# A change to a kernel

A Trainium2 kernel in raw Bass. Each change is traced through the code before it is run; then its result is given, and at the end why.

## The inputs

From the reference program:

~~~python
kernel_name = 'mk_seq_preln_d1_jaxref_r4_29c9e0'
_drawn_inputs = setup_inputs
def setup_inputs(seed: int=0):
    np.random.seed(seed)
    _w = jnp.asarray
    def _L0_attn_setup():
        import jax, jax.numpy as jnp
        import numpy as np
        NUM_HEADS = 16
        def _l2_normalize_complex(z):
            n = jnp.sqrt(jnp.sum(jnp.abs(z) ** 2, axis=-1, keepdims=True))
            return z / n
        key = jax.random.key(seed)
        k1, k2, k3, k4 = jax.random.split(key, 4)
        B, S, D = (4, 1024, 512)
        scale = 1.0 / np.sqrt(D)
        return {'x': jax.random.normal(k1, (B, S, D), dtype=jnp.float32), 'W_q': jax.random.normal(k2, (D, D), dtype=jnp.float32) * scale, 'W_kv': jax.random.normal(k3, (D, D), dtype=jnp.float32) * scale, 'W_o': jax.random.normal(k4, (D, D), dtype=jnp.float32) * scale}
    _L0_attn_in = _L0_attn_setup()
    def _L0_ffn_setup():
        import jax, jax.numpy as jnp
        import numpy as np
        B, S, H, I = (1, 64, 512, 1536)
        def _quantized_matmul(x, w, scale):
            wq = w.astype(jnp.float8_e4m3fn).astype(x.dtype)
            y = jnp.einsum('bsi,io->bso', x, wq)
            return y * scale
        key = jax.random.key(seed)
        ks = jax.random.split(key, 7)
        return {'x': jax.random.normal(ks[0], (B, S, H), dtype=jnp.float32), 'gate_w': jax.random.normal(ks[1], (H, I), dtype=jnp.float32) * 0.02, 'up_w': jax.random.normal(ks[2], (H, I), dtype=jnp.float32) * 0.02, 'down_w': jax.random.normal(ks[3], (I, H), dtype=jnp.float32) * 0.02, 'gate_scale': jax.random.uniform(ks[4], (I,), dtype=jnp.float32, minval=0.5, maxval=1.5), 'up_scale': jax.random.uniform(ks[5], (I,), dtype=jnp.float32, minval=0.5, maxval=1.5), 'down_scale': jax.random.uniform(ks[6], (H,), dtype=jnp.float32, minval=0.5, maxval=1.5)}
    _L0_ffn_in = _L0_ffn_setup()
    _d = {'L0_attn_x': _L0_attn_in['x'], 'L0_attn_W_q': _L0_attn_in['W_q'], 'L0_attn_W_kv': _L0_attn_in['W_kv'], 'L0_attn_W_o': _L0_attn_in['W_o'], 'L0_ffn_gate_w': _L0_ffn_in['gate_w'], 'L0_ffn_up_w': _L0_ffn_in['up_w'], 'L0_ffn_down_w': _L0_ffn_in['down_w'], 'L0_ffn_gate_scale': _L0_ffn_in['gate_scale'], 'L0_ffn_up_scale': _L0_ffn_in['up_scale'], 'L0_ffn_down_scale': _L0_ffn_in['down_scale']}
    _x0 = _d['L0_attn_x']
    _d['L0_attn_x'] = jax.random.normal(jax.random.fold_in(jax.random.key(seed), 1), (4, 512, 512), dtype=_x0.dtype)
    del _x0
    return _d
def setup_inputs(seed=0):
    import zlib
    import numpy as np
    out = dict(_drawn_inputs(seed))
    spreads = {}
    factors = {}
    for name, (base, spread) in spreads.items():
        noise = np.random.default_rng([zlib.crc32(name.encode()), seed]).standard_normal(out[name].shape)
        drawn = base * np.exp(spread * noise) if base else spread * noise
        out[name] = jnp.asarray(drawn.astype(out[name].dtype))
    for name, factor in factors.items():
        out[name] = (out[name] * factor).astype(out[name].dtype)
    return out
~~~

## The kernel

This version passes the check below. Parts that the changes do not touch are left out, as marked.

~~~python
import numpy as np
import concourse.bass as bass
from concourse import mybir
from contextlib import ExitStack
F32 = mybir.dt.float32
F32R = mybir.dt.float32r
F16 = mybir.dt.float16
F8 = mybir.dt.float8e4
ALU = mybir.AluOpType
ACT = mybir.ActivationFunctionType
AX = mybir.AxisListType
P = 128
NB = 4
NT = 4
KT = 4
# ... lines 16 to 18 left out
HD = 32
EPS = 1e-5
def constants():
    n = np.arange(HD)[:, None]
    j = np.arange(16)[None, :]
    ang = 2.0 * np.pi * n * j / HD
    alt = np.where(n[:, 0] % 2 == 0, 1.0, -1.0)
    fre, fim = np.sqrt(2.0) * np.cos(ang), -np.sqrt(2.0) * np.sin(ang)
    fre[:, 0], fim[:, 0] = 1.0, alt
    ire, iim = np.cos(ang) / HD, -np.sin(ang) / HD
    ire[:, 0], iim[:, 0] = 1.0 / HD, alt / HD
    fwd = np.zeros((P, P))
    inv = np.zeros((P, P))
    for h in range(4):
# ... lines 33 to 45 stand in the diff
    order = [("heads", 0, g) for g in range(2)] + [("fold", 0, k) for k in range(KT)]
    order += [("qk", 0, 0, 0), ("qk", 0, 1, 0)] + [("heads", 1, g) for g in range(2)]
    order += [("fold", 1, k) for k in range(KT)]
    order += [("qk", 0, t, w) for t in range(NT) for w in range(2) if t > 1 or w > 0]
    order += [("size",)] + [("wo", j) for j in range(KT)] + [("tri", 0, 0), ("tri", 0, 1)]
    order += [("pT", 0, 0), ("tri", 0, 2), ("tri", 0, 3), ("pT", 0, 1), ("o", 0, 0), ("pT", 0, 2), ("o", 0, 1),
# ... lines 52 to 60 stand in the diff
        order += [("o", b, 3)]
    at, before, last = {}, {}, {}
    for n, piece in enumerate(order):
        at[piece] = n % 8 if n < first else n % 2
        before[piece] = last.get(at[piece])
        last[at[piece]] = piece
    leaves = {}
    for n, piece in enumerate(order[:first]):
        leaves[n % 8] = piece
    return at, before, leaves
def build(nc, x, w_q, w_kv, woT, gate_w, up_w, down_w, gs_d, us_d, ds_d, cst_d, cst2_d, id_d, out):
    ctx = ExitStack()
    with ctx:
        def sb(name, shape, dt):
            return ctx.enter_context(nc.sbuf_tensor(name, shape, dt))
        def sem(name):
            return ctx.enter_context(nc.semaphore(name))
        cst = sb("cst", [P, 384], F32)
        gu = sb("gu", [P, 3, 8, 512], F16)
# ... lines 80 to 87 stand in the diff
        ks = sb("ks", [P, 2, NT, 512], F16)
        tu = sb("tu", [P, 2, 512], F32)
        pT = sb("pT", [P, 2, 512], F32R)
        h = sb("h", [P, 3, NT, 512], F32)
        hT = sb("hT", [P, 2, 2, KT, 512], F16)
# ... lines 93 to 96 left out
        zT = sb("zT", [P, NT, 2, 512], F16)
# ... lines 98 to 101 left out
        ones = sb("ones", [P, P], F32)
        size = sb("size", [P, 8], F32)
        half = sb("half", [P, 4, 1024], F8)
        near = sb("near", [P, 2, 1024], F8)
        own = sb("own", [P, 6, 512], F32)
        bst = sb("bst", [P, 8, 6], F32)
        mv1 = sb("mv1", [P, NT, 2], F32)
# ... lines 109 to 112 left out
        E1 = sb("E1", [P, 3, NT], F32)
        sc = sb("sc", [P, NT, 32], F32)
# ... lines 115 to 120 stand in the diff
        cst2 = sl[:, :, :].rearrange("p a n -> p (a n)")[:, 0:384]
        inv = cst2[:, 0:128]
# ... lines 123 to 132 left out
        ba = [bank("ba0"), bank("ba1")] + [bg, bu] + bd
        s_fold, s_qk, s_tri, s_pT, s_o = (sem("pe_" + n) for n in ("fold", "qk", "tri", "pT", "o"))
        s_g, s_u, s_d, s_wohi, s_wolo = (sem("pe_" + n) for n in ("g", "u", "d", "wohi", "wolo"))
        a_wf, a_xh, a_sq, a_cp, a_ks, a_row = (sem("act_" + n) for n in ("wf", "xh", "sq", "cp", "ks", "row"))
        a_ws, a_rt0 = sem("act_ws"), sem("act_rt0")
        s_size, a_size, a_unit, v_size, v_inv, p_ones = (
            sem(n) for n in ("pe_size", "act_size", "act_unit", "dve_size", "dve_inv", "pool_ones"))
        a_pT, a_hT, a_silu, a_fu, a_wohi, a_wolo = (sem("act_" + n) for n in ("pT", "hT", "silu", "fu", "wohi", "wolo"))
        a_rt1, a_rt2, a_tr, a_minus, a_half = (sem("act_" + n) for n in ("rt1", "rt2", "tr", "minus", "half"))
        v_one, v_zero, v_ws, v_head, v_wf = (sem("dve_" + n) for n in ("one", "zero", "ws", "head", "wf"))
        v_r1, v_xn, v_xl, s_heads = sem("dve_r1"), sem("dve_xn"), sem("dve_xl"), sem("pe_heads")
        v_sum, v_mv1, v_n1, v_kn, v_qn, v_T, v_U = (sem("dve_" + n) for n in ("sum", "mv1", "n1", "kn", "qn", "T", "U"))
        v_pT, v_h, v_mv2, v_n2, v_hn, v_hT = (sem("dve_" + n) for n in ("pT", "h", "mv2", "n2", "hn", "hT"))
        v_half = sem("dve_half")
        v_f, v_fu, v_y, v_out, v_near, v_rd = (
            sem("dve_" + n) for n in ("f", "fu", "y", "out", "near", "rd"))
        p_xl, p_carry, p_ks, p_re, p_im, p_z, p_out = (
            sem("pool_" + n) for n in ("xl", "carry", "ks", "re", "im", "z", "out"))
        d_xT = [sem(f"d_xT{t}") for t in range(NT)]
        d_x = [[sem(f"d_x{s}{t}") for t in range(NT)] for s in range(3)]
        d_o = [[sem(f"d_o{s}{t}") for t in range(NT)] for s in range(3)]
        d_w = [sem(f"d_w{n}") for n in range(NPR)]
        d_raw = [[sem(f"d_raw{w}{f}") for f in range(KT)] for w in range(2)]
# ... lines 156 to 161 stand in the diff
            for w, src in ((0, gate_w), (1, up_w)):
                pairs.append((src[P * j:P * j + P, :],
# ... lines 164 to 166 left out
        AT, BEFORE, LEAVES = tenancies()
        places = {"n0": raw[0], "n1": stage, "x2": h[:, 2, :, :], "g1": raw[1], "g2": woR, "e": own}
        def stage_at(n):
            name, half = STAGE[n]
# ... lines 171 to 175 left out
        def part_at(buf, n):
            part = buf[:, n % (4 if buf is half else 2), :]
# ... lines 178 to 182 left out
        def rounded(n):
            return v_rd, n + 1
# ... lines 185 to 188 left out
        def emptied(piece):
            kind, *at = piece
            if kind == "size":
                return v_size, 1
            if kind == "heads":
                return v_head, 3 * (2 * at[0] + at[1]) + 1
            if kind == "fold":
                return v_wf, 4 * at[0] + at[1] + 1
            if kind == "wo":
# ... lines 198 to 203 stand in the diff
        def d_done(n, t):
            if n < NB * NI - 3:
                return 4 * n + t + 1
            return 4 * (NB * NI - 3) + LAST.index((t, n % NI)) + 1
        T_OWN = [False, True, False, True] + [True] * 12
        def pT_at(b, t):
            return zT[:, t, :, :] if b == 0 else z_parts(t)
# ... lines 211 to 223 left out
        def xs_free(e, b, t):
            if 4 * b + t > 1:
                was_b, was_t = divmod(4 * b + t - 2, NT)
                e.wait_ge(d_xT[was_t], 32 * (was_b + 1))
# ... lines 228 to 233 stand in the diff
        SUM = "vavavava"
        def summed(j):
            return (v_ws if SUM[j] == "v" else a_ws), SUM[:j + 1].count(SUM[j])
        def folded(w, k):
            return 7 * w + KT + k
        def raw_rows(j):
            return raw[j // KT][:, j % KT, :]
        def vacant(e, piece):
            if BEFORE[piece] is not None:
                e.wait_ge(*emptied(BEFORE[piece]))
# ... lines 244 to 247 left out
        def pe_heads(e, w, g):
# ... lines 249 to 254 left out
            e.matmul(ba[AT["heads", w, g]][:, 0:2], heads, wsum[:, j:j + 2], start=True, stop=True).then_inc(s_heads, 1)
        def pe_fold(e, w, f):
            j = KT * w + f
            e.wait_ge(v_head, 3 * (j // 2) + 2 + j % 2)
            for k in range(KT):
# ... lines 260 to 263 left out
                if k == KT - 1 or f == KT - 1:
                    m.then_inc(s_fold, 1)
        def pe_qk(e, b, t, w):
            i = AT["qk", b, t, w]
            vacant(e, ("qk", b, t, w))
            for k in range(KT):
                for part_x, part_w in ((0, 0), (0, 1), (1, 0)):
                    if k == 0 and part_x == part_w:
                        e.wait_ge(d_xT[t], 32 * (b + 1))
                    if b == 0 and t == 0 and part_x == part_w:
                        e.wait_ge(v_wf, 4 * w + k + 1)
# ... lines 275 to 280 stand in the diff
            vacant(e, ("tri", b, t))
            e.wait_ge(p_ks, 4 * b + t + 1)
            if b == 0 and t == 0:
                e.wait_ge(a_tr, 1)
            for s in tiles:
                for part in range(2):
                    c = e.matmul(ba[i][:, :], tr16[:, 0 if s == t else 1, :], ks[:, part, s, :],
                                 start=s == tiles[0] and part == 0, stop=s == t and part == 1)
            c.then_inc(s_tri, 1)
        def pe_pT(e, b, t):
            i = AT["pT", b, t]
            vacant(e, ("pT", b, t))
            e.wait_ge(p_z, 4 * b + t + 1)
# ... lines 294 to 298 left out
        def pe_o(e, b, t):
            i = AT["o", b, t]
            src = pT_at(b, t)
# ... lines 302 to 326 left out
        def pe_wo_low(e, j):
# ... lines 328 to 331 left out
            e.matmul(ba[i][:, :], minus[:, :], wo[:, 0, j, :], start=False, stop=True,
                     skip_group_check=True).then_inc(s_wolo, 1)
# ... lines 334 to 380 left out
        def tensor_program(e):
# ... lines 382 to 461 left out
            pe_o(e, 1, 3)
            pe_down(e, 9)
# ... lines 464 to 470 stand in the diff
                    pe_qk(e, nxt, 1, 1)
# ... lines 472 to 480 stand in the diff
                pe_gate_up(e, b, 2)
                if nxt < NB:
# ... lines 483 to 516 left out
        def act_sum_w(e, j):
            e.wait_ge(d_raw[j // KT][j % KT], 16)
            e.activation(tu[:, j // 2 % 2, :], raw_rows(j), ACT.Abs, accum_out=wsum[:, j:j + 1]).then_inc(a_ws, 1)
        def act_root0(e, b, ts):
            piece = roots_of(b, ts[0])
            e.wait_ge(v_r1, 2 * piece + 1)
            e.activation(E1[:, 1, ts[0]:ts[-1] + 1], E1[:, 0, ts[0]:ts[-1] + 1], ACT.Sqrt).then_inc(a_rt0, 1)
        def act_xh(e, b, t):
            e.wait_ge(v_xn, 4 * b + t + 1)
            xs_free(e, b, t)
            e.activation(xs[:, t % 2, 0, :], xn[:, t % 2, :], ACT.Copy).then_inc(a_xh, 1)
        def act_wf(e, w, k):
            e.wait_ge(s_fold, folded(w, k))
            e.activation(wf[:, w, 0, k, :], ba[AT["fold", w, k]][:, :], ACT.Copy).then_inc(a_wf, 1)
        def act_qk(e, b, t, w):
            n = number(b, t, w)
            i = AT["qk", b, t, w]
            e.wait_ge(s_qk, n + 1)
            if n > 1:
                e.wait_ge(v_sum, n - 1)
            if b > 0 and t == 0:
                e.wait_ge(p_z, 4 * b)
            e.activation(tu[:, n % 2, :], ba[i][:, :], ACT.Square).then_inc(a_sq, 1)
            if b > 0:
                if w == 0 and b == 1:
                    e.wait_ge(s_pT, t + 1)
                elif w == 0:
                    e.wait_ge(s_o, 4 * (b - 1) + t + 1)
# ... lines 545 to 550 stand in the diff
            e.activation(Q[:, g, :], S[:, g, :], ACT.Sqrt).then_inc(a_rt1, 1)
        def act_sqrt2(e, b, ts):
# ... lines 553 to 556 left out
        def act_ks(e, b, t):
# ... lines 558 to 565 left out
            if b > 0:
                for part in range(2):
                    e.wait_ge(d_hT[part], 64 * b)
            e.activation(ks[:, 0, t, :], qk[:, t, 1, :], ACT.Copy).then_inc(a_ks, 1)
        def act_row(e, b, t):
# ... lines 571 to 573 left out
            e.activation(qk[96:128, t, 1, :], ba[AT["tri", b, t]][96:128, :], ACT.Copy).then_inc(a_row, 1)
            e.wait_ge(a_row, 3 * (b - 1) + t + 1)
            e.dma_start(qk[0:1, t, 1, :], qk[127:128, t, 1, :]).then_inc(d_carry, 16)
        def act_pT(e, t):
            e.wait_ge(s_pT, t + 1)
            e.activation(pT_at(0, t)[:, 0, :], ba[AT["pT", 0, t]][:, :], ACT.Copy).then_inc(a_pT, 1)
# ... lines 580 to 635 left out
        def scalar_program(e):
# ... lines 637 to 763 left out
            act_xh(e, 2, 1)
            act_fu(e, 10)
            act_xh(e, 2, 2)
# ... lines 767 to 770 left out
            act_hT(e, 1, 2)
            act_hT(e, 1, 3)
# ... lines 773 to 794 stand in the diff
                if nxt < NB:
                    act_row(e, nxt, 0)
                act_silu(e, b * NI + 3)
                if nxt < NB:
                    act_zh(e, nxt, 0)
                act_fu(e, b * NI + 2)
                if nxt < NB:
                    act_ks(e, nxt, 1)
# ... lines 803 to 816 left out
                act_silu(e, b * NI + 6)
                if nxt < NB:
# ... lines 819 to 824 stand in the diff
                if nxt < NB:
                    act_hT(e, nxt, 0)
# ... lines 827 to 832 left out
                    act_hT(e, nxt, 2)
                    act_hT(e, nxt, 3)
# ... lines 835 to 850 stand in the diff
            e.tensor_reduce(wsum[:, j:j + 1], raw_rows(j), AX.X, ALU.add,
                            apply_absolute_value=True).then_inc(v_ws, 1)
        def dve_head(e, w, g):
            j = KT * w + 2 * g
            e.wait_ge(s_heads, 2 * w + g + 1)
            e.reciprocal(per_head[:, j:j + 2], ba[AT["heads", w, g]][:, 0:2]).then_inc(v_head, 1)
            e.wait_ge(v_head, 3 * (2 * w + g) + 1)
            for n in (j, j + 1):
                e.tensor_scalar(fs[:, n, :], fwd, per_head[:, n:n + 1], None, ALU.mult).then_inc(v_head, 1)
        def dve_zero(e):
            e.memset(ks[:, 0, 0, :], 0.0).then_inc(v_zero, 1)
        def dve_wf(e, w, k):
            e.wait_ge(a_wf, 4 * w + k + 1)
            e.tensor_tensor(wf[:, w, 1, k, :], ba[AT["fold", w, k]][:, :], wf[:, w, 0, k, :],
                            ALU.subtract).then_inc(v_wf, 1)
        def dve_round(e, n):
            e.wait_ge(d_w[n], 16)
            e.tensor_scalar(part_at(near, n), stage_at(n), 2.0, -2.0, ALU.min, ALU.max, saturate=False).then_inc(v_near, 1)
            e.wait_ge(*clamped(n))
            e.wait_ge(*halved(n))
            e.scalar_tensor_tensor(out=pairs[n][1], in0=part_at(half, n), scalar=1.0, in1=part_at(near, n),
                                   op0=ALU.max, op1=ALU.mult).then_inc(v_rd, 1)
        def dve_sum(e, b, t, w):
            n = number(b, t, w)
            v = tu[:, n % 2, :].rearrange("p (c j) -> p c j", c=NH)
            e.wait_ge(a_sq, n + 1)
            e.tensor_reduce(S[:, t, NH * w:NH * w + NH], v, AX.X, ALU.add).then_inc(v_sum, 1)
        def dve_stats1(e, b, t):
            e.wait_ge(*x_landed(b, t))
            e.bn_stats(bst[:, t, :], h[:, b % 3, t, :]).then_inc(v_mv1, 1)
            e.wait_ge(v_mv1, 2 * (4 * b + t) + 1)
            e.bn_aggr(mv1[:, t, :], bst[:, t, :]).then_inc(v_mv1, 1)
        def dve_root0_head(e, b, ts):
            g = slice(ts[0], ts[-1] + 1)
            e.wait_ge(v_mv1, 2 * (4 * b + ts[-1]) + 2)
            e.tensor_scalar(E1[:, 0, g], mv1[:, g, 1], EPS, None, ALU.add).then_inc(v_r1, 1)
        def dve_root0_tail(e, b, ts):
            g = slice(ts[0], ts[-1] + 1)
            piece = roots_of(b, ts[0])
            e.wait_ge(a_rt0, piece + 1)
            e.reciprocal(E1[:, 2, g], E1[:, 1, g]).then_inc(v_r1, 1)
        def dve_xn(e, b, t):
            e.wait_ge(v_r1, 2 * roots_of(b, t) + 2)
            if 4 * b + t > 1:
# ... lines 895 to 900 stand in the diff
        def dve_refine(e, sem_, at, e_ap, q_ap, y_ap, a_ap, out_ap):
            e.reciprocal(y_ap, q_ap).then_inc(sem_, 1)
            e.wait_ge(sem_, at + 1)
            e.scalar_tensor_tensor(out=a_ap, in0=y_ap, scalar=-0.5, in1=y_ap, op0=ALU.mult, op1=ALU.mult).then_inc(sem_, 1)
            e.wait_ge(sem_, at + 2)
            e.tensor_tensor(a_ap, a_ap, e_ap, ALU.mult).then_inc(sem_, 1)
            e.wait_ge(sem_, at + 3)
            e.scalar_tensor_tensor(out=out_ap, in0=a_ap, scalar=1.5, in1=y_ap, op0=ALU.add, op1=ALU.mult).then_inc(sem_, 1)
        def dve_norm_tail(e, b, ts):
            g = slice(ts[0], ts[-1] + 1)
            piece = n1_of(b, ts[0])
            e.wait_ge(a_rt1, piece + 1)
            dve_refine(e, v_n1, 4 * piece, S[:, g, :], Q[:, g, :], y0[:, g, :], Q[:, g, :], sc[:, g, :])
        def head_scale(t, w):
# ... lines 915 to 921 stand in the diff
            n = 4 * b + t
            bank_ = ba[AT["tri", b, t]]
            qn, own = qk[:, t, 0, :], T_OWN[n]
            buf = tu if own else ff
            T, U = buf[:, 0, :], buf[:, 1, :]
# ... lines 927 to 930 left out
            if b > 0:
                e.wait_ge(p_z, n)
            elif t > 1:
                e.wait_ge(p_z, t - 1)
            if own:
                e.wait_ge(v_sum, 8 * (b + 1))
            e.tensor_tensor(T, qn, bank_[:, :], ALU.mult).then_inc(v_T, 1)
            (q_re, q_im), (c_re, c_im) = split_parts(qn), split_parts(bank_[:, :])
            u_re, u_im = split_parts(U)
            e.tensor_tensor(u_re, q_re, c_im, ALU.mult).then_inc(v_T, 1)
            e.tensor_tensor(u_im, q_im, c_re, ALU.mult).then_inc(v_U, 1)
        def dve_pT(e, t):
            e.wait_ge(a_pT, t + 1)
            dst = pT_at(0, t)
            e.tensor_tensor(dst[:, 1, :], ba[AT["pT", 0, t]][:, :], dst[:, 0, :], ALU.subtract).then_inc(v_pT, 1)
        def dve_wo_size(e):
            e.wait_ge(s_size, 1)
            e.tensor_reduce(size[:, 4:5], ba[AT["size",]][:, 0:KT], AX.X, ALU.add).then_inc(v_size, 1)
# ... lines 949 to 1033 left out
        def vector_program(e):
# ... lines 1035 to 1207 left out
            dve_xn(e, 2, 3)
# ... lines 1209 to 1211 left out
            dve_fu(e, 11)
            dve_hT(e, 1, 2)
# ... lines 1214 to 1250 stand in the diff
                dve_fu(e, b * NI + 2)
                if nxt < NB:
                    dve_zl(e, nxt, 0)
                    dve_scale(e, nxt, 2, 1)
                dve_f(e, b * NI + 4)
                if nxt < NB:
                    dve_scale(e, nxt, 2, 0)
# ... lines 1258 to 1263 stand in the diff
                dve_f(e, b * NI + 5)
                if nxt < NB:
                    dve_o(e, nxt, 0)
                dve_fu(e, b * NI + 4)
                if nxt < NB:
                    dve_scale(e, nxt, 3, 0)
                dve_f(e, b * NI + 6)
                dve_fu(e, b * NI + 5)
# ... lines 1272 to 1279 stand in the diff
                    dve_o(e, nxt, 3)
                    dve_ln2_head(e, nxt, range(NT))
                dve_fu(e, b * NI + 6)
                if nxt < NB:
                    dve_ln2_tail(e, nxt, range(NT))
                    dve_hn(e, nxt, 0)
# ... lines 1286 to 1304 stand in the diff
                if nxt < NB:
# ... lines 1306 to 1325 stand in the diff
            dve_scale_out(e, NB - 1, 3)
            dve_out(e)
        def pool_ones(e):
            e.memset(ones[:, :], 1.0).then_inc(p_ones, 1)
        def pool_xl(e, b, t):
# ... lines 1331 to 1336 stand in the diff
                e.wait_ge(d_carry, 16 * (3 * (b - 1) + t))
                e.tensor_tensor(qk[0:1, t, 1, :], qk[0:1, t, 1, :], qk[0:1, t - 1, 1, :], ALU.add).then_inc(p_carry, 1)
            e.wait_ge(a_ks, 4 * b + t + 1)
            e.tensor_tensor(ks[:, 1, t, :], qk[:, t, 1, :], ks[:, 0, t, :], ALU.subtract).then_inc(p_ks, 1)
        def pool_product(e, b, t):
            n = 4 * b + t
            buf = tu if T_OWN[n] else ff
            qn = qk[:, t, 0, :]
# ... lines 1345 to 1347 left out
            e.tensor_tensor(q_re, t_re, t_im, ALU.subtract).then_inc(p_re, 1)
            e.tensor_tensor(q_im, u_re, u_im, ALU.add).then_inc(p_im, 1)
            e.wait_ge(p_re, n + 1)
            e.wait_ge(p_im, n + 1)
            e.tensor_copy(slot_0(qn), slot_0(buf[:, 0, :])).then_inc(p_z, 1)
        def pool_out(e, b, t):
            hh = h[:, b % 3, t, :]
            e.wait_ge(v_y, 4 * b + t + 1)
            e.tensor_tensor(hh, y_at(b, t), hh, ALU.add).then_inc(p_out, 1)
        def pool_out_half(e):
            hh = h[:, (NB - 1) % 3, 2, 256:512]
            e.wait_ge(v_y, 4 * (NB - 1) + 3)
            e.tensor_tensor(hh, sl[:, 0, 256:512], hh, ALU.add).then_inc(p_out, 1)
        def gpsimd_program(e):
# ... lines 1362 to 1389 left out
            for b in range(1, NB):
# ... lines 1391 to 1395 left out
                if nxt < NB:
# ... lines 1397 to 1400 left out
                    pool_product(e, nxt, 1)
                    pool_product(e, nxt, 2)
# ... lines 1403 to 1412 stand in the diff
        def sp_xT(e, b, t):
            if b > 1:
                e.wait_ge(s_qk, number(b - 2, t, 1) + 1)
            e.wait_ge(a_xh, 4 * b + t + 1)
            for part in range(2):
# ... lines 1418 to 1423 stand in the diff
                e.wait_ge(s_fold, folded(0, KT - 1))
                e.wait_ge(*rounded(1))
            elif b == 1:
                e.wait_ge(*rounded(14))
            else:
                e.wait_ge(s_u, NI * (b - 1))
            for part in range(2):
                e.dma_start(hT[:, b % 2, part, :, P * t:P * t + P], ks[:, part, t, :], transpose=True).then_inc(d_hT[part], 16)
# ... lines 1432 to 1436 left out
        def sp_x(e, b, t):
            if b == 2:
                e.wait_ge(*rounded(2 + t // 2))
# ... lines 1440 to 1442 left out
        def sp_weights(e, n):
            before = stage_before(n)
            if before is not None:
                e.wait_ge(*rounded(before))
            elif STAGE[n][0] == "n0":
                e.wait_ge(s_fold, folded(0, KT - 1))
# ... lines 1449 to 1473 left out
        def sync_program(e):
# ... lines 1475 to 1541 left out
            for b in range(1, NB):
# ... lines 1543 to 1553 left out
                if nxt < NB:
                    sp_zT(e, nxt, 0)
                    sp_zT(e, nxt, 1)
# ... lines 1557 to 1573 stand in the diff
                e.wait_ge(d_o[0][t], 16 * 2)
                e.wait_ge(d_o[1][t], 16)
# ... lines 1576 to 1624 left out
~~~

## The check

Each version is built for the chip and then run in the instruction-level simulator with its race detector on. The run must end, and the outputs must be finite and agree with the reference within bounds. A version can fail by a data race, a semaphore race, a deadlock, NaN or inf, wrong values, a read of memory that it has not written, or a refusal by the build. The simulator fills memory that was never written with NaN and refuses most reads of bytes that still belong to an earlier tile.

## Change 1, to the kernel above

~~~diff
--- before.py
+++ after.py
@@ -33,13 +33,17 @@
         r = slice(HD * h, HD * h + HD)
         fwd[r, r] = np.concatenate([fre, fim], 1)
         inv[r, r] = np.concatenate([ire, iim], 1)
-    heads = np.kron(np.eye(4), np.ones((HD, HD))) / 2.0 ** 14
+    heads = np.kron(np.eye(4), np.ones((HD, HD))) / 2.0 ** 13
     ident = np.eye(P)
     tri = np.triu(np.ones((P, P)))
     ones = np.ones((P, P))
     return (np.concatenate([fwd, heads, ident], 1).astype(np.float32),
             np.concatenate([inv, tri, ones], 1).astype(np.float32))
 NPR = 18
+SEVEN = (1, 6, 2, 7, 5, 4, 3)
+X_BLOCK = {1: 0, 2: 2, 4: 4, 5: 6, 6: 8, 7: 10, 3: 12}
+X_PIECE = {1: 0, 2: 0, 4: 1, 5: 1, 6: 1, 7: 2, 3: 2}
+X_COLS = ((0, 512), (512, 1280), (1280, 1792))
 STAGE = (("n0", 0), ("n0", 1), ("x2", 0), ("x2", 1), ("g1", 0), ("g1", 1), ("g2", 0), ("g2", 1), ("e", 0),
          ("e", 1), ("e", 2), ("n1", 0), ("n1", 1), ("n1", 0), ("n1", 1), ("e", 0), ("e", 1), ("e", 2))
 def tenancies():
@@ -52,9 +56,12 @@
               ("pT", 0, 3), ("o", 0, 2), ("o", 0, 3), ("qk", 1, 0, 0), ("qk", 1, 0, 1)]
     first = len(order)
     for b in range(1, NB):
-        if b > 1:
-            order += [("qk", b, 0, w) for w in range(2)]
-        order += [("qk", b, t, w) for t in (1, 2, 3) for w in range(2)]
+        if b == NB - 1:
+            order += [("seven", j, p) for j in range(2) for p in SEVEN]
+        else:
+            if b > 1:
+                order += [("qk", b, 0, w) for w in range(2)]
+            order += [("qk", b, t, w) for t in (1, 2, 3) for w in range(2)]
         order += [("tri", b, 0)]
         for t in range(NT):
             order += ([("o", b, t - 1)] if t else []) + ([("tri", b, t + 1)] if t < NT - 1 else [])
@@ -80,8 +87,7 @@
         dw = sb("dw", [P, NI, 512], F32R)
         wf = sb("wf", [P, 2, 2, KT, 512], F16)
         wo = sb("wo", [P, 2, KT, 512], F16)
-        xn = sb("xn", [P, 2, 512], F32)
-        xs = sb("xs", [P, 2, 2, 512], F16)
+        xw = sb("xw", [P, 4096], F16)
         xT = sb("xT", [P, 2, 2, KT, 512], F16)
         fs = sb("fs", [P, 8, P], F32)
         qk = sb("qk", [P, NT, 2, 512], F32)
@@ -115,6 +121,18 @@
         E2 = sb("E2", [P, 5, NT], F32)
         wsum = sb("wsum", [P, 8], F32)
         per_head = sb("per_head", [P, 8], F32)
+        xn = xw[:, 0:2048].bitcast(F32).rearrange("p (a n) -> p a n", a=2)
+        xs = xw[:, 2048:4096].rearrange("p (t a n) -> p t a n", t=2, a=2)
+        xs7 = xw[:, 0:3584].rearrange("p (a n) -> p a n", a=2)
+        xts = xT[:, :, :, :, :].rearrange("p b a k n -> p (b a k n)")[:, 0:7168].rearrange("p (a k n) -> p a k n", a=2, k=14)
+        whole = own[:, 4:6, :].rearrange("p a n -> p (a n)")
+        halves = half[:, :, :].rearrange("p a n -> p (a n)").bitcast(F32)
+        slots = [halves[:, 0:512], whole[:, 0:512], whole[:, 512:1024], halves[:, 512:1024]]
+        w_sum = {1: zT[:, 0:2, :, :], 2: zT[:, 2:4, :, :],
+                 3: own[:, 0:2, :].rearrange("p a n -> p (a n)").bitcast(F16).rearrange("p (a k n) -> p a k n", a=2, k=2),
+                 4: own[:, 2:4, :].rearrange("p a n -> p (a n)").bitcast(F16).rearrange("p (a k n) -> p a k n", a=2, k=2)}
+        p1 = fs[:, :, :].rearrange("p a n -> p (a n)").rearrange("p (a n) -> p a n", a=2)
+        u3 = near[:, :, :].rearrange("p a n -> p (a n)").bitcast(F32)
         fwd = cst[:, 0:128]
         heads = cst[:, 128:256]
         ident = cst[:, 256:384]
@@ -156,6 +174,10 @@
         d_hT = [sem("d_hT_high"), sem("d_hT_low")]
         d_zT = [sem(f"d_zT{t}") for t in range(NT)]
         a_zh, v_zl = sem("act_zh"), sem("dve_zl")
+        s_seven, a_p1, a_xh7, p_xl7, a_th, v_tl = (
+            sem(n) for n in ("pe_seven", "act_p1", "act_xh7", "pool_xl7", "act_th", "dve_tl"))
+        v_t, v_x7, v_s7, v_u2, v_u3, v_c = (sem("dve_" + n) for n in ("t", "x7", "s7", "u2", "u3", "c"))
+        d_x7 = [sem(f"d_x7{n}") for n in range(3)]
         d_cst, d_cst2, d_id, d_wo, d_sc, d_carry = (sem("d_" + n) for n in ("cst", "cst2", "id", "wo", "sc", "carry"))
         pairs = []
         for j in range(NI // 2):
@@ -198,6 +220,10 @@
                 return a_wolo, at[0] + 1
             if kind == "qk":
                 return a_cp, number(*at) + 1
+            if kind == "seven":
+                j, p = at
+                return {1: (a_p1, j + 1), 6: (v_u2, j + 1), 2: (a_cp, 25 + j), 7: (v_u3, j + 1), 5: (v_c, 3 * j + 1),
+                        4: (v_c, 3 * j + 2), 3: (v_c, 3 * j + 3)}[p]
             return {"tri": v_U, "pT": v_pT, "o": v_h}[kind], 4 * at[0] + at[1] + 1
         LAST = [(t, i) for t in range(3) for i in (NI - 3, NI - 2)] + [(t, NI - 1) for t in range(3)]
         LAST += [(3, i) for i in (NI - 3, NI - 2, NI - 1)]
@@ -228,6 +254,8 @@
         def x_low_done(b, t):
             return (v_xl, 1) if (b, t) == (0, 0) else (p_xl, 4 * b + t)
         def number(b, t, w):
+            if b == NB - 1:
+                return 8 * b + 4 * (t % 2) + (0, 3, 2, 1)[2 * (t // 2) + w]
             return 2 * w + t if b == 0 and t < 2 else 8 * b + 2 * t + w
         def roots_of(b, t):
             return t if b == 0 else NT - 1 + b
@@ -275,6 +303,21 @@
                     m = e.matmul(ba[i][:, :], xT[:, b % 2, part_x, k, P * t:P * t + P], wf[:, w, part_w, k, :],
                                  start=k == 0 and part_x == part_w, stop=k == KT - 1 and part_x == 1)
             m.then_inc(s_qk, 1)
+        def pe_seven(e, j, p):
+            i, n = AT["seven", j, p], 7 * j + SEVEN.index(p)
+            held = {1: wf[:, 0, :, 0:2, :], 2: wf[:, 0, :, 2:4, :], 3: wf[:, 1, :, 2:4, :], 4: w_sum[4],
+                    5: w_sum[1], 6: w_sum[2], 7: w_sum[3]}[p]
+            vacant(e, ("seven", j, p))
+            e.wait_ge(d_x7[X_PIECE[p]], 32 * (j + 1))
+            if n == 1:
+                e.wait_ge(v_tl, 8)
+            first = p not in (2, 3)
+            for k in range(2):
+                for part_x, part_w in ((0, 0), (0, 1), (1, 0)):
+                    m = e.matmul(ba[i][:, :], xts[:, part_x, X_BLOCK[p] + k, P * j:P * j + P], held[:, part_w, k, :],
+                                 start=first and k == 0 and part_x == part_w, stop=k == 1 and part_x == 1,
+                                 skip_group_check=True)
+            m.then_inc(s_seven, 1)
         def pe_tri(e, b, t):
             i = AT["tri", b, t]
             tiles = range(t + 1) if b == 0 else (t,)
@@ -464,7 +507,7 @@
             pe_down(e, 10)
             for b in range(1, NB):
                 nxt = b + 1
-                if nxt < NB:
+                if nxt < NB - 1:
                     pe_qk(e, nxt, 0, 0)
                     pe_qk(e, nxt, 0, 1)
                     pe_qk(e, nxt, 1, 0)
@@ -472,9 +515,13 @@
                     pe_qk(e, nxt, 2, 0)
                     pe_qk(e, nxt, 2, 1)
                     pe_qk(e, nxt, 3, 0)
+                elif nxt < NB:
+                    for j in range(2):
+                        for p in SEVEN:
+                            pe_seven(e, j, p)
                 pe_gate_up(e, b, 0)
                 pe_down(e, b * NI - 1)
-                if nxt < NB:
+                if nxt < NB - 1:
                     pe_qk(e, nxt, 3, 1)
                 pe_gate_up(e, b, 1)
                 pe_down(e, b * NI)
@@ -545,6 +592,41 @@
                 else:
                     e.wait_ge(v_hT, 4 * (b - 1) + t + 1)
             e.activation(qk[:, t, w, :], ba[i][:, :], ACT.Copy).then_inc(a_cp, 1)
+        def act_th(e, k, n):
+            if k == 0 and n == 1:
+                e.wait_ge(s_o, 4)
+                e.wait_ge(*rounded(17))
+            e.wait_ge(v_t, 8 * k + {1: 3, 3: 5, 2: 6, 4: 8}[n])
+            e.activation(w_sum[n][:, 0, k, :], slots[n - 1], ACT.Copy).then_inc(a_th, 1)
+        def act_xh7(e, j, n):
+            e.wait_ge(v_x7, 2 * (j + 1)) if n == 0 else e.wait_ge(v_s7, 4 * j + 2 * n)
+            if j == 0 and n == 0:
+                for was_t in (2, 3):
+                    e.wait_ge(d_xT[was_t], 32 * (NB - 1))
+            if j > 0:
+                e.wait_ge(d_x7[n], 32)
+            lo, hi = X_COLS[n]
+            src = (slots[0], whole[:, 256:1024], slots[3])[n]
+            e.activation(xs7[:, 0, lo:hi], src, ACT.Copy).then_inc(a_xh7, 1)
+        def act_p1(e, j):
+            e.wait_ge(s_seven, 7 * j + 1)
+            if j == 0:
+                e.wait_ge(s_fold, folded(1, KT - 1))
+            e.activation(p1[:, j, :], ba[AT["seven", j, 1]][:, :], ACT.Copy).then_inc(a_p1, 1)
+        def act_sq7(e, t, w):
+            n = number(NB - 1, t, w)
+            if (t, w) == (t % 2, 0):
+                e.wait_ge(a_cp, 25 + t)
+            else:
+                e.wait_ge(v_c, 3 * (t % 2) + {(1, 1): 1, (1, 0): 2, (0, 1): 3}[t // 2, w])
+            e.wait_ge(v_sum, n - 1)
+            if n == 8 * (NB - 1):
+                e.wait_ge(p_z, 4 * (NB - 1))
+            e.activation(tu[:, n % 2, :], qk[:, t, w, :], ACT.Square).then_inc(a_sq, 1)
+        def act_first7(e, j):
+            e.wait_ge(s_seven, 7 * j + 3)
+            e.wait_ge(s_o, 4 * (NB - 2) + j + 1)
+            e.activation(qk[:, j, 0, :], ba[AT["seven", j, 2]][:, :], ACT.Copy).then_inc(a_cp, 1)
         def act_sqrt1(e, b, ts):
             g = slice(ts[0], ts[-1] + 1)
             e.wait_ge(v_sum, 8 * b + 2 * ts[-1] + 2)
@@ -773,22 +855,41 @@
             act_xh(e, 2, 3)
             for b in range(1, NB):
                 nxt = b + 1
-                if nxt < NB:
+                if nxt < NB - 1:
                     act_qk(e, nxt, 0, 0)
                     act_qk(e, nxt, 0, 1)
+                    act_th(e, 0, 1)
                     act_qk(e, nxt, 1, 0)
+                    act_th(e, 0, 3)
+                    act_th(e, 0, 2)
                     act_qk(e, nxt, 1, 1)
+                    act_th(e, 0, 4)
                     act_qk(e, nxt, 2, 0)
+                    act_th(e, 1, 1)
+                    act_th(e, 1, 3)
+                    act_th(e, 1, 2)
+                    act_th(e, 1, 4)
+                elif nxt < NB:
+                    for j in range(2):
+                        act_p1(e, j)
+                        act_first7(e, j)
+                        act_sq7(e, j, 0)
+                        act_sq7(e, 2 + j, 1)
+                        act_sq7(e, 2 + j, 0)
+                        act_sq7(e, j, 1)
                 act_silu(e, b * NI)
-                if nxt < NB:
+                if nxt < NB - 1:
                     act_qk(e, nxt, 2, 1)
                     act_qk(e, nxt, 3, 0)
+                elif nxt < NB:
+                    act_sqrt1(e, nxt, range(NT))
                 act_fu(e, b * NI)
-                if nxt < NB:
+                if nxt < NB - 1:
                     act_qk(e, nxt, 3, 1)
                 act_silu(e, b * NI + 1)
                 if nxt < NB:
-                    act_sqrt1(e, nxt, range(NT))
+                    if nxt < NB - 1:
+                        act_sqrt1(e, nxt, range(NT))
                     act_ks(e, nxt, 0)
                 act_fu(e, b * NI + 1)
                 act_silu(e, b * NI + 2)
@@ -819,6 +920,11 @@
                     act_zh(e, nxt, 3)
                 act_fu(e, b * NI + 6)
                 act_silu(e, b * NI + 7)
+                if b + 2 < NB:
+                    act_root0(e, b + 2, range(NT))
+                    act_xh7(e, 0, 0)
+                    act_xh7(e, 0, 1)
+                    act_xh7(e, 0, 2)
                 if nxt < NB:
                     act_sqrt2(e, nxt, range(NT))
                 act_silu(e, b * NI + 8)
@@ -835,16 +941,12 @@
                 act_silu(e, b * NI + 10)
                 act_fu(e, b * NI + 9)
                 if b + 2 < NB:
-                    act_root0(e, b + 2, range(NT))
-                    act_xh(e, b + 2, 0)
+                    act_xh7(e, 1, 0)
+                    act_xh7(e, 1, 1)
+                    act_xh7(e, 1, 2)
                 act_fu(e, b * NI + 10)
                 act_silu(e, b * NI + 11)
-                if b + 2 < NB:
-                    act_xh(e, b + 2, 1)
-                    act_xh(e, b + 2, 2)
                 act_fu(e, b * NI + 11)
-                if b + 2 < NB:
-                    act_xh(e, b + 2, 3)
             act_out(e)
         def dve_sum_w(e, j):
             e.wait_ge(d_raw[j // KT][j % KT], 16)
@@ -895,6 +997,65 @@
                 e.wait_ge(*x_low_done(*divmod(4 * b + t - 2, NT)))
             e.tensor_scalar(xn[:, t % 2, :], h[:, b % 3, t, :], mv1[:, t, 0:1], E1[:, 2, t:t + 1], ALU.subtract,
                             ALU.mult).then_inc(v_xn, 1)
+        def dve_t(e, k, n):
+            q, c, c2, q2 = ((0, k), (1, k), (1, 2 + k), (0, 2 + k))
+            whole_of = {1: q, 2: c, 4: c2, 7: q2}
+            slot_of = {1: 0, 2: 2, 4: 1, 7: 3}
+            if n in whole_of:
+                w, kk = whole_of[n]
+                if k == 0 and n == 1:
+                    e.wait_ge(*rounded(17))
+                if k > 0:
+                    e.wait_ge(v_tl, {1: 1, 2: 2, 4: 3, 7: 4}[n])
+                if n == 1 and k == 0:
+                    e.wait_ge(v_wf, 8)
+                e.tensor_tensor(slots[slot_of[n]], wf[:, w, 0, kk, :], wf[:, w, 1, kk, :], ALU.add).then_inc(v_t, 1)
+                return
+            e.wait_ge(v_t, 8 * k + n - 1)
+            out, a, b_ = {3: (0, 2, 0), 5: (2, 1, 2), 6: (1, 1, 0), 8: (3, 3, 1)}[n]
+            e.tensor_tensor(slots[out], slots[a], slots[b_], ALU.subtract).then_inc(v_t, 1)
+        def dve_tl(e, k, n):
+            at = {1: 0, 3: 1, 2: 2, 4: 3}[n]
+            e.wait_ge(a_th, 4 * k + at + 1)
+            e.tensor_tensor(w_sum[n][:, 1, k, :], slots[n - 1], w_sum[n][:, 0, k, :], ALU.subtract).then_inc(v_tl, 1)
+        def dve_x7(e, j, half_):
+            b, t = NB - 1, j + 2 * half_
+            if j == 0 and half_ == 0:
+                e.wait_ge(v_r1, 2 * roots_of(b, t) + 2)
+                e.wait_ge(v_tl, 8)
+            if j > 0:
+                e.wait_ge(p_xl7, 3)
+            e.tensor_scalar(slots[half_], h[:, b % 3, t, :], mv1[:, t, 0:1], E1[:, 2, t:t + 1], ALU.subtract,
+                            ALU.mult).then_inc(v_x7, 1)
+        def dve_s7(e, j, n):
+            a, b_, s12, s34 = slots
+            out, p, q, how = {1: (s12[:, 0:256], b_[:, 0:256], b_[:, 256:512], ALU.add),
+                              2: (s12[:, 256:512], s12[:, 0:256], a[:, 0:256], ALU.subtract),
+                              3: (s34[:, 0:256], a[:, 0:256], b_[:, 0:256], ALU.subtract),
+                              4: (s34[:, 256:512], a[:, 256:512], s12[:, 256:512], ALU.subtract)}[n]
+            e.wait_ge(v_x7, 2 * j + 2)
+            if n in (2, 4):
+                e.wait_ge(v_s7, 4 * j + n // 2)
+            e.tensor_tensor(out, p, q, how).then_inc(v_s7, 1)
+        def dve_u2(e, j):
+            e.wait_ge(s_seven, 7 * j + 2)
+            e.wait_ge(a_p1, j + 1)
+            e.tensor_tensor(p1[:, j, :], ba[AT["seven", j, 6]][:, :], p1[:, j, :], ALU.add).then_inc(v_u2, 1)
+        def dve_u3(e, j):
+            e.wait_ge(s_seven, 7 * j + 4)
+            e.wait_ge(v_u2, j + 1)
+            if j == 0:
+                e.wait_ge(*rounded(17))
+            e.tensor_tensor(u3, ba[AT["seven", j, 7]][:, :], p1[:, j, :], ALU.add).then_inc(v_u3, 1)
+        def dve_c(e, j, p):
+            t, w, other = {5: (2 + j, 1, u3), 4: (2 + j, 0, u3), 3: (j, 1, p1[:, j, :])}[p]
+            e.wait_ge(s_seven, 7 * j + {5: 5, 4: 6, 3: 7}[p])
+            if w == 0:
+                e.wait_ge(s_o, 4 * (NB - 2) + t + 1)
+            else:
+                e.wait_ge(v_hT, 4 * (NB - 2) + t + 1)
+            e.wait_ge(v_u3, j + 1)
+            e.tensor_tensor(qk[:, t, w, :], ba[AT["seven", j, p]][:, :], other, ALU.add).then_inc(v_c, 1)
         def dve_xl(e):
             e.wait_ge(a_xh, 1)
             e.tensor_tensor(xs[:, 0, 1, :], xn[:, 0, :], xs[:, 0, 0, :], ALU.subtract).then_inc(v_xl, 1)
@@ -915,7 +1076,12 @@
             return sc[:, t, NH * w:NH * w + NH].unsqueeze(2).broadcast_to([P, NH, HD])
         def dve_scale(e, b, t, w):
             e.wait_ge(v_n1, 4 * n1_of(b, t) + 4)
-            e.wait_ge(a_cp, number(b, t, w) + 1)
+            if b < NB - 1:
+                e.wait_ge(a_cp, number(b, t, w) + 1)
+            elif (t // 2, w) == (0, 0):
+                e.wait_ge(a_cp, 25 + t)
+            else:
+                e.wait_ge(v_c, 6)
             e.tensor_tensor(split_heads(qk[:, t, w, :]), split_heads(qk[:, t, w, :]), head_scale(t, w),
                             ALU.mult).then_inc(v_kn if w else v_qn, 1)
         def dve_product(e, b, t):
@@ -1214,37 +1380,75 @@
             dve_hT(e, 1, 3)
             for b in range(1, NB):
                 nxt = b + 1
-                if nxt < NB:
+                if nxt < NB - 1:
                     dve_sum(e, nxt, 0, 0)
+                    dve_t(e, 0, 1)
                     dve_sum(e, nxt, 0, 1)
+                    dve_t(e, 0, 2)
+                    dve_t(e, 0, 3)
                     dve_sum(e, nxt, 1, 0)
+                    dve_t(e, 0, 4)
+                    dve_t(e, 0, 5)
                     dve_sum(e, nxt, 1, 1)
+                    dve_t(e, 0, 6)
+                    dve_t(e, 0, 7)
                     dve_sum(e, nxt, 2, 0)
+                    dve_t(e, 0, 8)
+                    dve_tl(e, 0, 1)
+                    dve_t(e, 1, 1)
+                    dve_tl(e, 0, 3)
+                    dve_t(e, 1, 2)
+                    dve_t(e, 1, 3)
+                    dve_tl(e, 0, 2)
+                    dve_t(e, 1, 4)
+                    dve_t(e, 1, 5)
+                    dve_t(e, 1, 6)
+                elif nxt < NB:
+                    for j in range(2):
+                        dve_u2(e, j)
+                        dve_u3(e, j)
+                        dve_sum(e, nxt, j, 0)
+                        dve_c(e, j, 5)
+                        dve_c(e, j, 4)
+                        dve_sum(e, nxt, 2 + j, 1)
+                        dve_c(e, j, 3)
+                        dve_sum(e, nxt, 2 + j, 0)
+                        dve_sum(e, nxt, j, 1)
                 dve_f(e, b * NI)
                 dve_scale_out(e, b - 1, 0)
                 dve_fu(e, b * NI)
-                if nxt < NB:
+                if nxt < NB - 1:
                     dve_sum(e, nxt, 2, 1)
                 dve_scale_out(e, b - 1, 1)
-                if nxt < NB:
+                if nxt < NB - 1:
                     dve_sum(e, nxt, 3, 0)
                 dve_scale_out(e, b - 1, 2)
                 dve_scale_out(e, b - 1, 3)
-                if nxt < NB:
+                if nxt < NB - 1:
                     dve_sum(e, nxt, 3, 1)
+                elif nxt < NB:
+                    dve_norm_tail(e, nxt, range(NT))
+                    dve_scale(e, nxt, 0, 1)
                 dve_f(e, b * NI + 1)
-                if nxt < NB:
+                if nxt < NB - 1:
                     dve_norm_tail(e, nxt, range(NT))
                     dve_scale(e, nxt, 0, 1)
                 if b + 2 < NB:
                     dve_stats1(e, b + 2, 0)
                 dve_fu(e, b * NI + 1)
+                if b + 2 < NB:
+                    dve_tl(e, 0, 4)
+                    dve_t(e, 1, 7)
                 if nxt < NB:
                     dve_scale(e, nxt, 0, 0)
                     dve_scale(e, nxt, 1, 1)
                 dve_f(e, b * NI + 2)
                 if nxt < NB:
                     dve_product(e, nxt, 0)
+                if b + 2 < NB:
+                    dve_t(e, 1, 8)
+                    dve_tl(e, 1, 1)
+                    dve_tl(e, 1, 3)
                 dve_f(e, b * NI + 3)
                 if nxt < NB:
                     dve_scale(e, nxt, 1, 0)
@@ -1258,6 +1462,11 @@
                     dve_product(e, nxt, 1)
                     dve_scale(e, nxt, 3, 1)
                 dve_fu(e, b * NI + 3)
+                if b + 2 < NB:
+                    dve_tl(e, 1, 2)
+                    dve_tl(e, 1, 4)
+                    dve_stats1(e, b + 2, 1)
+                    dve_stats1(e, b + 2, 2)
                 if nxt < NB:
                     dve_zl(e, nxt, 1)
                     dve_product(e, nxt, 2)
@@ -1272,8 +1481,19 @@
                 if nxt < NB:
                     dve_product(e, nxt, 3)
                     dve_zl(e, nxt, 2)
+                if b + 2 < NB:
+                    dve_stats1(e, b + 2, 3)
+                    dve_root0_head(e, b + 2, range(NT))
+                if nxt < NB:
                     dve_zl(e, nxt, 3)
                     dve_o(e, nxt, 1)
+                if b + 2 < NB:
+                    dve_root0_tail(e, b + 2, range(NT))
+                    dve_x7(e, 0, 0)
+                    dve_x7(e, 0, 1)
+                    for n in (1, 2, 3, 4):
+                        dve_s7(e, 0, n)
+                if nxt < NB:
                     dve_o(e, nxt, 2)
                 dve_f(e, b * NI + 7)
                 if nxt < NB:
@@ -1286,19 +1506,11 @@
                 dve_f(e, b * NI + 8)
                 if nxt < NB:
                     dve_hT(e, nxt, 0)
-                if b + 2 < NB:
-                    dve_stats1(e, b + 2, 1)
-                if nxt < NB:
                     dve_hn(e, nxt, 1)
                 dve_fu(e, b * NI + 7)
-                if b + 2 < NB:
-                    dve_stats1(e, b + 2, 2)
                 if nxt < NB:
                     dve_hn(e, nxt, 2)
                     dve_hT(e, nxt, 1)
-                if b + 2 < NB:
-                    dve_stats1(e, b + 2, 3)
-                if nxt < NB:
                     dve_hn(e, nxt, 3)
                     dve_hT(e, nxt, 2)
                 dve_f(e, b * NI + 9)
@@ -1306,20 +1518,15 @@
                     dve_hT(e, nxt, 3)
                 dve_fu(e, b * NI + 8)
                 if b + 2 < NB:
-                    dve_root0_head(e, b + 2, range(NT))
+                    dve_x7(e, 1, 0)
+                    dve_x7(e, 1, 1)
+                    for n in (1, 2, 3, 4):
+                        dve_s7(e, 1, n)
                 dve_fu(e, b * NI + 9)
-                if b + 2 < NB:
-                    dve_root0_tail(e, b + 2, range(NT))
-                    dve_xn(e, b + 2, 0)
-                    dve_xn(e, b + 2, 1)
                 dve_f(e, b * NI + 10)
                 dve_fu(e, b * NI + 10)
-                if b + 2 < NB:
-                    dve_xn(e, b + 2, 2)
                 dve_f(e, b * NI + 11)
                 dve_fu(e, b * NI + 11)
-                if b + 2 < NB:
-                    dve_xn(e, b + 2, 3)
             for t in range(3):
                 dve_scale_out(e, NB - 1, t)
             dve_out_half(e)
@@ -1331,6 +1538,16 @@
             e.wait_ge(a_xh, 4 * b + t + 1)
             xs_free(e, b, t)
             e.tensor_tensor(xs[:, t % 2, 1, :], xn[:, t % 2, :], xs[:, t % 2, 0, :], ALU.subtract).then_inc(p_xl, 1)
+        def pool_xl7(e, j, n):
+            lo, hi = X_COLS[n]
+            src = (slots[0], whole[:, 256:1024], slots[3])[n]
+            e.wait_ge(a_xh7, 3 * j + n + 1)
+            if j == 0 and n == 0:
+                for was_t in (2, 3):
+                    e.wait_ge(d_xT[was_t], 32 * (NB - 1))
+            if j > 0:
+                e.wait_ge(d_x7[n], 32)
+            e.tensor_tensor(xs7[:, 1, lo:hi], src, xs7[:, 0, lo:hi], ALU.subtract).then_inc(p_xl7, 1)
         def pool_ks(e, b, t):
             if b > 0 and t > 0:
                 e.wait_ge(v_kn, 4 * b + t + 1)
@@ -1403,10 +1620,9 @@
                     pool_ks(e, nxt, 3)
                     pool_product(e, nxt, 3)
                 if b + 2 < NB:
-                    pool_xl(e, b + 2, 0)
-                    pool_xl(e, b + 2, 1)
-                    pool_xl(e, b + 2, 2)
-                    pool_xl(e, b + 2, 3)
+                    for j in range(2):
+                        for n in range(3):
+                            pool_xl7(e, j, n)
             pool_out(e, NB - 1, 0)
             pool_out(e, NB - 1, 1)
             pool_out_half(e)
@@ -1418,6 +1634,14 @@
                 if part == 1:
                     e.wait_ge(*x_low_done(b, t))
                 e.dma_start(xT[:, b % 2, part, :, P * t:P * t + P], xs[:, t % 2, part, :], transpose=True).then_inc(d_xT[t], 16)
+        def sp_x7(e, j, n):
+            lo, hi = X_COLS[n]
+            if j == 0 and n == 0:
+                e.wait_ge(s_qk, 8 * (NB - 1))
+            for part in range(2):
+                e.wait_ge((a_xh7, p_xl7)[part], 3 * j + n + 1)
+                e.dma_start(xts[:, part, lo // P:hi // P, P * j:P * j + P], xs7[:, part, lo:hi],
+                            transpose=True).then_inc(d_x7[n], 16)
         def sp_hT(e, b, t):
             e.wait_ge(v_hT, 4 * b + t + 1)
             if b == 0:
@@ -1557,17 +1781,18 @@
                     sp_zT(e, nxt, 2)
                     sp_zT(e, nxt, 3)
                 if b + 2 < NB:
-                    sp_xT(e, b + 2, 0)
-                if nxt < NB:
+                    sp_x7(e, 0, 0)
+                    sp_x7(e, 0, 1)
+                    sp_x7(e, 0, 2)
+                if nxt < NB:
+                    sp_hT(e, nxt, 0)
                     sp_hT(e, nxt, 1)
-                if b + 2 < NB:
-                    sp_xT(e, b + 2, 1)
-                    sp_xT(e, b + 2, 2)
-                    sp_xT(e, b + 2, 3)
-                if nxt < NB:
-                    sp_hT(e, nxt, 0)
                     sp_hT(e, nxt, 2)
                     sp_hT(e, nxt, 3)
+                if b + 2 < NB:
+                    sp_x7(e, 1, 0)
+                    sp_x7(e, 1, 1)
+                    sp_x7(e, 1, 2)
             for t in (0, 1, 3):
                 sp_out(e, NB - 1, t)
             for t in range(NT):
~~~

### Trace

**Step 1, inventory in diff order.**
- `heads` is divided by 2^13 instead of 2^14. `SEVEN`, `X_BLOCK`, `X_PIECE` and `X_COLS` are new.
- `tenancies` gives b=3 fourteen `seven` pieces in `ba[0]`/`ba[1]` in place of eight `qk` pieces.
- `xn` and `xs` become views of `xw`. New views are `xs7`, `xts` (over `xT`), `slots` (over `half` and `own[4:6]`), `w_sum` (over `zT` and `own[0:4]`), `p1` (over `fs`) and `u3` (over `near`).
- Fifteen semaphores are added, along with `emptied("seven")` and a new `number` for b=3.
- PE gains `pe_seven`, and the b=2 trip uses it.
- ACT gains `act_th`, `act_xh7`, `act_p1`, `act_sq7`, `act_first7`, placed in the loop.
- DVE gains `dve_t`, `dve_tl`, `dve_x7`, `dve_s7`, `dve_u2`, `dve_u3`, `dve_c`; statistics for b=3 move earlier.
- Pool gains `pool_xl7`. SP gains `sp_x7`, and the `sp_hT` order changes.

**Step 2, sizes of the views.** `xw` holds 4096 F16 = 8192 bytes, the same as the old `xn` plus `xs` (4096 + 4096). `xs7` takes 3584 = 2 × 1792, matching `X_COLS`. `xts` takes 7168 = 2 × 14 × 256 out of 8192. `halves` is 4096 bytes = 1024 F32. `u3` is 2048 bytes = 512 F32. `p1` is 1024 F32. `own[:, 0:2]` is 2048 F16 = 2 × 2 × 512. All fit, and no growth arises.

**Step 3, is the seven-product algebra right?** Let B11 = q(k), B12 = c(k), B22 = c2, B21 = q2. `dve_t` gives slot 0 = c−q (T1), slot 2 = B22−B12 (T3), slot 1 = B22−T1 (T2), slot 3 = B21−T2 (−T4). `dve_s7` gives S1 = A21+A22, S2 = S1−A11, S3 = A11−A21, S4 = A12−S2. `X_BLOCK` places A11, A12, A22, S1, S2, S3, S4 at 0, 2, 4, 6, 8, 10, 12. The outputs are P1+P2, then P5+U3, then −P4+U3, then P5+P3+U2. These are the four right blocks. The factor in `heads` halves all folded weights; the later per-head norm has no printed epsilon, so the scale cancels.

**Step 4, do the accumulating products meet the right bank?** Alternate banks put P1, P2, P5, P3 in one and P6, P7, P4 in the other; with seven pieces, j=1 swaps them. `first = p not in (2, 3)` leaves P2 adding to P1 and P3 adding to P5. The Trainium skill's PSUM page says a matmul without the first flag adds where the bit is set, and P1 and P5 have set it. `vacant` orders P2 after `a_p1` and P3 after `v_c` 3j+1, so the reads between do not collide.

**Step 5, the b=3 counts.** `number` gives (0,0)=24, (2,1)=25, (2,0)=26, (0,1)=27, then 28 to 31 for (1,0), (3,1), (3,0), (1,1). `dve_sum` and `act_sq7` both run in that order. `act_first7` brings `a_cp` to 25 and 26, which `dve_scale` and `emptied` use. On the b=2 trip DVE does `u2`, `u3`, sum, `c5`, `c4`, sum, `c3`, and ACT's squares wait for `v_c` 1, 2, 3. No cycle shows there.

**Step 6, the x staging.** `act_xh7(0,0)` waits for both `d_xT[2]` and `d_xT[3]` at 96, so old `xs` and `xn` reads are over. `sp_x7(0,0)` waits for `s_qk` 24, so `xT` is free. For j=1, `dve_x7` waits for `p_xl7` 3, and both writers wait for `d_x7[n]` 32. The j=1 DMAs thus cannot fill the j=0 count.

**Step 7, the weight sums on the b=1 trip.** What does each `act_th` wait for, and where does DVE supply it? The wait is
`e.wait_ge(v_t, 8 * k + {1: 3, 3: 5, 2: 6, 4: 8}[n])`.
For k=0 the values are 3, 5, 6, 8. For k=1 they are 11, 13, 14, 16.
In `scalar_program`, with nxt=2, the block ends `act_qk(e, nxt, 2, 0)`, `act_th(e, 1, 1)`, `act_th(e, 1, 3)`, `act_th(e, 1, 2)`, `act_th(e, 1, 4)`, and only after it comes `act_silu(e, b * NI)`.
On DVE the first block issues `dve_t(e, 0, 1)` to `dve_t(e, 0, 8)`, giving 8, and then `dve_t(e, 1, 1)` to `dve_t(e, 1, 6)`, giving 14. Within it, `dve_tl(0,1)`, `(0,3)`, `(0,2)` need `a_th` 1, 2, 3, all before the k=1 copies on ACT. Thus 11, 13 and 14 arrive and `act_th(1,2)` passes.

**Step 8, where do the fifteenth and sixteenth increments come from?** `dve_t(e, 1, 7)` stands after `dve_fu(e, b * NI + 1)`, and `dve_t(e, 1, 8)` after `dve_product(e, nxt, 0)`. `act_th(1,4)` needs 16 and holds ACT, whose stream is in order.
Before those two, DVE must pass `dve_sum(e, nxt, 2, 1)`. Its number is 8·2 + 2·2 + 1 = 21, so `e.wait_ge(a_sq, n + 1)` asks for 22. The twenty-second `a_sq` is made by `act_qk(e, nxt, 2, 1)`, which ACT issues after `act_silu(e, b * NI)` and so after `act_th(1,4)`. `a_sq` stands at 21 after `act_qk(2,2,0)`.
ACT therefore waits for `v_t` 16 while DVE waits for `a_sq` 22 at the latest. The body of `dve_f` is left out; DVE may stop there earlier for silu, but the printed sum wait alone closes the cycle. No other printed code increments `v_t`.

**Step 9, could another engine break the cycle?** PE can finish `qk(2,2,1)`, but its square and its copy are ACT instructions behind the blocked one. Pool and SP increment neither `v_t` nor `a_sq`. The wait has no condition on timing, so every schedule reaches it.

**Step 10, remaining places.** `act_root0(3)` follows `act_silu(b*NI+7)`, while `dve_root0_tail` precedes `dve_o(2,2)`. In the bank order `o(2,2)` waits for `o(2,1)` and `o(2,3)` for `tri(2,3)`, both drained before the tail, so no cycle is visible there. Whether hidden lines use `zT` or `own` again after b=0 is left out and stays undecided.

**Step 11, weighing.** The arithmetic, views and bank hand-overs trace clean. The ACT/DVE cycle on the b=1 trip is certain from printed lines and comes before any `seven` product runs. Any hidden reuse of a buffer would be only possible. The forecast is a hang, with ACT stopped at `act_th(e, 1, 4)`.

Verdict before the run: it deadlocks (chance of passing: 3 in 100).

### Result

The version deadlocked.

~~~text
DeadlockException: Deadlock detected!
simulate(): machine quiescent with 25 timeline(s) still parked — deadlock:
  core 0 I-1277: parked on SemWait { wait: SyncWait { sync_type: semaphore, id: 113, ant_name: Some("act_cp"), wait_mode: sem_ge_imm, wait_value: Some(20), wait_reg: None }, receive_overhead_ns: 12 }
  core 0 I-213: parked on SemWait { wait: SyncWait { sync_type: semaphore, id: 170, ant_name: Some("pool_out"), wait_mode: sem_ge_imm, wait_value: Some(1), wait_reg: None }, receive_overhead_ns: 0 }
  core 0 I-2991: parked on SemWait { wait: SyncWait { sync_type: semaphore, id: 239, ant_name: Some("dve_t"), wait_mode: sem_ge_imm, wait_value: Some(6), wait_reg: None }, receive_overhead_ns: 8 }
  core 0 I-4065: parked on SemWait { wait: SyncWait { sync_type: semaphore, id: 112, ant_name: Some("act_sq"), wait_mode: sem_ge_imm, wait_value: Some(20), wait_reg: None }, receive_overhead_ns: 7 }
[cut]
~~~

## Trying a fix

The message, cut after four entries, shows an earlier cycle than step 8's. `dve_t` 6 is the wait of `act_th(e, 0, 2)`; `act_sq` 20 is that of `dve_sum(e, nxt, 1, 1)`, number 19. The sixth increment is `dve_t(e, 0, 6)`, behind that sum; the twentieth square is `act_qk(e, nxt, 1, 1)`, behind that copy. `act_cp` 20 is the wait of PE's next tenant, `qk(2,2,1)`.

The added interleaving repeats the slip: `act_th(e, 0, 4)` wants 8, but `dve_t(e, 0, 8)` follows `dve_sum(e, nxt, 2, 0)`, whose square follows that copy. `act_th(e, 1, 4)` wants 16, as step 8 found.

Each `v_t` count must precede any sum whose square ACT issues later. Moving DVE's work forward keeps ACT's order and `v_tl`'s order; delaying ACT's last copy would lean on left-out bodies.

~~~diff
--- before.py
+++ after.py
@@ -1390,9 +1390,9 @@
                     dve_t(e, 0, 4)
                     dve_t(e, 0, 5)
+                    dve_t(e, 0, 6)
                     dve_sum(e, nxt, 1, 1)
-                    dve_t(e, 0, 6)
                     dve_t(e, 0, 7)
+                    dve_t(e, 0, 8)
                     dve_sum(e, nxt, 2, 0)
-                    dve_t(e, 0, 8)
                     dve_tl(e, 0, 1)
                     dve_t(e, 1, 1)
@@ -1404,4 +1404,7 @@
                     dve_t(e, 1, 5)
                     dve_t(e, 1, 6)
+                    dve_tl(e, 0, 4)
+                    dve_t(e, 1, 7)
+                    dve_t(e, 1, 8)
                 elif nxt < NB:
                     for j in range(2):
@@ -1437,7 +1440,4 @@
                     dve_stats1(e, b + 2, 0)
                 dve_fu(e, b * NI + 1)
-                if b + 2 < NB:
-                    dve_tl(e, 0, 4)
-                    dve_t(e, 1, 7)
                 if nxt < NB:
                     dve_scale(e, nxt, 0, 0)
@@ -1447,5 +1447,4 @@
                     dve_product(e, nxt, 0)
                 if b + 2 < NB:
-                    dve_t(e, 1, 8)
                     dve_tl(e, 1, 1)
                     dve_tl(e, 1, 3)
~~~

Counts 6, 8 and 16 now come from DVE work that needs only squares and copies ACT has already issued, so the three cycles open. `dve_tl(e, 0, 4)` still stands fourth and frees slot 3 before `dve_t(e, 1, 7)`; no space is added. The hang may have hidden a fault in later trips: a reuse of `zT`, `own` or `half` in left-out lines, or the moved statistics. The later printed counts trace clean, so passing is somewhat likelier than not. Chance of passing: 62 in 100.

The patched version passed the check.

The pass confirms that the reordered DVE stream ends the hang. The hunks were tested together, so none is proven alone, and the patched version was not run on a chip. The patch cures the fault and keeps ACT's interleaving. It gives up having `dve_tl(e, 0, 4)`, `dve_t(e, 1, 7)` and `dve_t(e, 1, 8)` among the later feed-forward work. The printed lines show no further place to mend.

## Why change 1 failed

The Trainium skill's PSUM page calls the ScalarE and VectorE queues strict FIFO, so a wait can be met only if its producer stands behind nothing that needs the waiter's later work. Before the change these blocks held squares and their sums, and a square waited for the sum two places earlier. A chip would hang too: the skill's hang-debugging page lists unsatisfiable semaphore waits as a cause.

The trace in hindsight. The outcome was right through a later cycle that the failing run did not reach. Steps 7 and 8 decided it.

Step 7, "Thus 11, 13 and 14 arrive", is false: `dve_t` stops at 5. The k=0 targets 3, 5, 6, 8 were listed but not set against the sums between the DVE calls.

Step 8, "`act_th(1,4)` needs 16 and holds ACT", is false in its second half: `act_th(e, 0, 2)` holds ACT. Its "`a_sq` stands at 21 after `act_qk(2,2,0)`" counts that point of ACT's stream rightly, but the run does not reach the point, and `a_sq` stops at 19. Its "ACT therefore waits for `v_t` 16 while DVE waits for `a_sq` 22 at the latest" is false: they wait for 6 and 20.

Step 9, "PE can finish `qk(2,2,1)`", is false: its bank needs `act_cp` 20. Its "every schedule reaches it" is false too: ACT stops earlier, in every schedule.

Step 11, "ACT stopped at `act_th(e, 1, 4)`", is false: it stopped at `act_th(e, 0, 2)`.

The cycle of step 8 is real in the code but masked; the patched version lacks it. On step 10's doubt about reused buffers, the patched version's pass shows no fault.

To carry over. When waits are interleaved into two in-order engine streams, test every wait in issue order, from the first, against what the producing engine must pass before that increment, and follow up the earliest that cannot be met.
